# Clearing the batch-norm aggregate tile and regrouping the waits in both layer-norm statistics blocks of a pre-LN decoder layer

A Trainium2 kernel in raw Bass, reviewed for correctness before it was run.

## The reference

~~~python
import numpy as np
import jax
import jax.numpy as jnp
def _softmax(x, axis=-1):
    return jax.nn.softmax(x, axis=axis)
def _gelu(x):
    return jax.nn.gelu(x, approximate=True)
def _silu(x):
    return jax.nn.silu(x)
def _sigmoid(x):
    return jax.nn.sigmoid(x)
def _layernorm(x, axis=-1, eps=1e-05):
    m = jnp.mean(x, axis=axis, keepdims=True)
    v = jnp.var(x, axis=axis, keepdims=True)
    return (x - m) / jnp.sqrt(v + eps)
def _scatter_add(tgt, idx, src, axis=0):
    return tgt.at[idx].add(src)
def _segment_sum(src, seg, n):
    return jax.ops.segment_sum(src, seg, n)
kernel_name = 'mk_decoder_preln_d1_seqx_r4_574ece'
def setup_inputs(seed: int=0):
    np.random.seed(seed)
    _w = jnp.asarray
    def _rec_inputs():
        import jax
        import jax.numpy as jnp
        _rk = jax.random.key(seed)
        x = 7.22e-05 + 1 * jax.random.normal(jax.random.fold_in(_rk, 1), (32, 100, 512), jnp.float32)
        _lenS = 100 - jax.random.randint(jax.random.fold_in(_rk, 7), (32,), 0, max(1, 100 // 4) + 1, jnp.int32)
        _lenS2 = 361 - jax.random.randint(jax.random.fold_in(_rk, 8), (32,), 0, max(1, 361 // 4) + 1, jnp.int32)
        _ctx_512P = jax.random.normal(jax.random.fold_in(_rk, 11), (32, 16, 128), jnp.float32)
        _ctx_512c = jax.random.dirichlet(jax.random.fold_in(_rk, 511), 0.3 * jnp.ones((16,), jnp.float32), (32, 361))
        _ctx_512t = jnp.einsum('bsk,bkd->bsd', _ctx_512c, _ctx_512P)
        _ctx_512t = _ctx_512t * jax.lax.rsqrt(jnp.mean(jnp.square(_ctx_512t)) + 1e-12) * 0.953939
        ctx_512 = -0.000514642 + 1.00011 * (_ctx_512t + 0.3 * jax.random.normal(jax.random.fold_in(_rk, 611), (32, 361, 128), jnp.float32))
        return (x, ctx_512)
    x, ctx_512 = _rec_inputs()
    def _L0_attn_setup():
        import jax, jax.numpy as jnp
        import numpy as np
        EPS = 1e-06
        def rms_norm(x, scale):
            x32 = x.astype(jnp.float32)
            mean2 = jnp.mean(jnp.square(x32), axis=-1, keepdims=True)
            return x32 * jax.lax.rsqrt(mean2 + EPS) * scale
        key = jax.random.key(seed)
        ks = jax.random.split(key, 7)
        B, S, E, H, D = (2, 512, 512, 16, 128)
        w_std = 1.0 / np.sqrt(E)
        x = jax.random.normal(ks[0], (B, S, E), jnp.float32)
        wq = jax.random.normal(ks[1], (E, H, D), jnp.float32) * w_std
        wk = jax.random.normal(ks[2], (E, H, D), jnp.float32) * w_std
        wv = jax.random.normal(ks[3], (E, H, D), jnp.float32) * w_std
        wo = jax.random.normal(ks[4], (H, D, E), jnp.float32) * (1.0 / np.sqrt(H * D))
        q_scale = jnp.ones((D,), jnp.float32)
        k_scale = jnp.ones((D,), jnp.float32)
        return {'x': x, 'wq': wq, 'wk': wk, 'wv': wv, 'wo': wo, 'q_scale': q_scale, 'k_scale': k_scale}
    _L0_attn_all = _L0_attn_setup()
    _L0_attn_in = {k: v for k, v in _L0_attn_all.items() if k in ('wq', 'wk', 'wv', 'wo', 'q_scale', 'k_scale')}
    del _L0_attn_all
    def _L0_xattn_setup():
        import jax, jax.numpy as jnp
        import numpy as np
        B, S, H, NH, L = (2, 512, 512, 16, 128)
        HD = H // NH
        key = jax.random.key(seed)
        k1, k2, k3, k4, k5 = jax.random.split(key, 5)
        scale = 0.02
        return {'q': jax.random.normal(k1, (B, S, H), dtype=jnp.float32), 'latent_kv': jax.random.normal(k2, (B, S, L), dtype=jnp.float32), 'Wq': jax.random.normal(k3, (H, H), dtype=jnp.float32) * scale, 'Wkv_expand': jax.random.normal(k4, (2 * H, L), dtype=jnp.float32) * scale, 'Wout': jax.random.normal(k5, (H, H), dtype=jnp.float32) * scale}
    _L0_xattn_all = _L0_xattn_setup()
    _L0_xattn_in = {k: v for k, v in _L0_xattn_all.items() if k in ('Wq', 'Wkv_expand', 'Wout')}
    del _L0_xattn_all
    def _L0_ffn_setup():
        import jax, jax.numpy as jnp
        import numpy as np
        B, S, D = (4, 512, 512)
        DFF = 1408
        E, K, R = (8, 2, 16)
        SCALING = 32.0 / 16.0
        key = jax.random.key(seed)
        ks = jax.random.split(key, 12)
        s = lambda k, shape, scale: jax.random.normal(k, shape, dtype=jnp.float32) * scale
        return {'x': s(ks[0], (B, S, D), 1.0), 'Wg': s(ks[1], (DFF, D), 0.02), 'Wu': s(ks[2], (DFF, D), 0.02), 'Wd': s(ks[3], (D, DFF), 0.02), 'Wr': s(ks[4], (E, D), 0.02), 'Ag': s(ks[5], (E, R, D), 0.02), 'Bg': s(ks[6], (E, DFF, R), 0.02), 'Au': s(ks[7], (E, R, D), 0.02), 'Bu': s(ks[8], (E, DFF, R), 0.02), 'Ad': s(ks[9], (E, R, DFF), 0.02), 'Bd': s(ks[10], (E, D, R), 0.02)}
    _L0_ffn_all = _L0_ffn_setup()
    _L0_ffn_in = {k: v for k, v in _L0_ffn_all.items() if k in ('Wg', 'Wu', 'Wd', 'Wr', 'Ag', 'Bg', 'Au', 'Bu', 'Ad', 'Bd')}
    del _L0_ffn_all
    return {'x': x, 'ctx_512': ctx_512, 'L0_attn_wq': _L0_attn_in['wq'], 'L0_attn_wk': _L0_attn_in['wk'], 'L0_attn_wv': _L0_attn_in['wv'], 'L0_attn_wo': _L0_attn_in['wo'], 'L0_attn_q_scale': _L0_attn_in['q_scale'], 'L0_attn_k_scale': _L0_attn_in['k_scale'], 'L0_xattn_Wq': _L0_xattn_in['Wq'], 'L0_xattn_Wkv_expand': _L0_xattn_in['Wkv_expand'], 'L0_xattn_Wout': _L0_xattn_in['Wout'], 'L0_ffn_Wg': _L0_ffn_in['Wg'], 'L0_ffn_Wu': _L0_ffn_in['Wu'], 'L0_ffn_Wd': _L0_ffn_in['Wd'], 'L0_ffn_Wr': _L0_ffn_in['Wr'], 'L0_ffn_Ag': _L0_ffn_in['Ag'], 'L0_ffn_Bg': _L0_ffn_in['Bg'], 'L0_ffn_Au': _L0_ffn_in['Au'], 'L0_ffn_Bu': _L0_ffn_in['Bu'], 'L0_ffn_Ad': _L0_ffn_in['Ad'], 'L0_ffn_Bd': _L0_ffn_in['Bd']}
def reference(x, ctx_512, L0_attn_wq, L0_attn_wk, L0_attn_wv, L0_attn_wo, L0_attn_q_scale, L0_attn_k_scale, L0_xattn_Wq, L0_xattn_Wkv_expand, L0_xattn_Wout, L0_ffn_Wg, L0_ffn_Wu, L0_ffn_Wd, L0_ffn_Wr, L0_ffn_Ag, L0_ffn_Bg, L0_ffn_Au, L0_ffn_Bu, L0_ffn_Ad, L0_ffn_Bd):
    import jax
    import jax.numpy as jnp
    def _L0_attn_ref(x, wq, wk, wv, wo, q_scale, k_scale):
        import jax, jax.numpy as jnp
        import numpy as np
        EPS = 1e-06
        def rms_norm(x, scale):
            x32 = x.astype(jnp.float32)
            mean2 = jnp.mean(jnp.square(x32), axis=-1, keepdims=True)
            return x32 * jax.lax.rsqrt(mean2 + EPS) * scale
        q = jnp.einsum('bse,ehd->bshd', x, wq)
        k = jnp.einsum('bse,ehd->bshd', x, wk)
        v = jnp.einsum('bse,ehd->bshd', x, wv)
        qn = rms_norm(q, q_scale)
        kn = rms_norm(k, k_scale)
        scores = jnp.einsum('bqhd,bkhd->bhqk', qn, kn)
        attn = jax.nn.softmax(scores, axis=-1)
        out = jnp.einsum('bhqk,bkhd->bqhd', attn, v)
        return jnp.einsum('bqhd,hde->bqe', out, wo)
    def _L0_xattn_ref(q, latent_kv, Wq, Wkv_expand, Wout):
        import jax, jax.numpy as jnp
        import numpy as np
        B, S, H, NH, L = (2, 512, 512, 16, 128)
        HD = H // NH
        b, sq, _ = q.shape
        sk = latent_kv.shape[1]
        qp = q @ Wq.T
        kv = latent_kv @ Wkv_expand.T
        k, v = jnp.split(kv, 2, axis=-1)
        qh = qp.reshape(b, sq, NH, HD).transpose(0, 2, 1, 3)
        kh = k.reshape(b, sk, NH, HD).transpose(0, 2, 1, 3)
        vh = v.reshape(b, sk, NH, HD).transpose(0, 2, 1, 3)
        inv_sqrt_d = 1.0 / jnp.sqrt(jnp.float32(HD))
        scores = jnp.einsum('bhqd,bhkd->bhqk', qh, kh) * inv_sqrt_d
        causal = jnp.tril(jnp.ones((sq, sk), dtype=bool))
        scores = jnp.where(causal, scores, jnp.finfo(scores.dtype).min)
        attn = jax.nn.softmax(scores, axis=-1)
        out = jnp.einsum('bhqk,bhkd->bhqd', attn, vh)
        out = out.transpose(0, 2, 1, 3).reshape(b, sq, H)
        return out @ Wout.T
    def _L0_ffn_ref(x, Wg, Wu, Wd, Wr, Ag, Bg, Au, Bu, Ad, Bd):
        import jax, jax.numpy as jnp
        import numpy as np
        B, S, D = (4, 512, 512)
        DFF = 1408
        E, K, R = (8, 2, 16)
        SCALING = 32.0 / 16.0
        b, s, d = x.shape
        xf = x.reshape(-1, d)
        gate_base = xf @ Wg.T
        up_base = xf @ Wu.T
        base_out = jax.nn.silu(gate_base) * up_base @ Wd.T
        router_logits = xf @ Wr.T
        probs = jax.nn.softmax(router_logits.astype(jnp.float32), axis=-1)
        topw, topi = jax.lax.top_k(probs, K)
        topw = topw.astype(x.dtype)
        expert_w = jnp.sum(jax.nn.one_hot(topi, E, dtype=x.dtype) * topw[..., None], axis=1)
        def expert_step(acc, params):
            Ag_e, Bg_e, Au_e, Bu_e, Ad_e, Bd_e, we = params
            g_lora = xf @ Ag_e.T @ Bg_e.T * SCALING
            u_lora = xf @ Au_e.T @ Bu_e.T * SCALING
            h = jax.nn.silu(gate_base + g_lora) * (up_base + u_lora)
            d_delta = h @ Ad_e.T @ Bd_e.T * SCALING
            return (acc + d_delta * we[:, None], None)
        acc0 = jnp.zeros_like(base_out)
        acc, _ = jax.lax.scan(expert_step, acc0, (Ag, Bg, Au, Bu, Ad, Bd, expert_w.T))
        return (base_out + acc).reshape(b, s, d)
    x = x + _L0_attn_ref(_layernorm(x, axis=-1), L0_attn_wq, L0_attn_wk, L0_attn_wv, L0_attn_wo, L0_attn_q_scale, L0_attn_k_scale)
    x = x + _L0_xattn_ref(_layernorm(x, axis=-1), ctx_512, L0_xattn_Wq, L0_xattn_Wkv_expand, L0_xattn_Wout)
    x = x + _L0_ffn_ref(_layernorm(x, axis=-1), L0_ffn_Wg, L0_ffn_Wu, L0_ffn_Wd, L0_ffn_Wr, L0_ffn_Ag, L0_ffn_Bg, L0_ffn_Au, L0_ffn_Bu, L0_ffn_Ad, L0_ffn_Bd)
    return x
_drawn_inputs = setup_inputs
def setup_inputs(seed=0):
    import zlib
    import numpy as np
    out = dict(_drawn_inputs(seed))
    spreads = {'L0_attn_q_scale': (1.0, 0.2), 'L0_attn_k_scale': (1.0, 0.2)}
    factors = {'L0_xattn_Wq': 8.0,
     'L0_ffn_Wr': 8.0,
     'L0_ffn_Ag': 8.0,
     'L0_ffn_Bg': 8.0,
     'L0_ffn_Au': 8.0,
     'L0_ffn_Bu': 8.0,
     'L0_ffn_Ad': 8.0,
     'L0_ffn_Bd': 8.0,
     'L0_ffn_Wd': 55.868}
    for name, (base, spread) in spreads.items():
        noise = np.random.default_rng([zlib.crc32(name.encode()), seed]).standard_normal(out[name].shape)
        drawn = base * np.exp(spread * noise) if base else spread * noise
        out[name] = jnp.asarray(drawn.astype(out[name].dtype))
    for name, factor in factors.items():
        out[name] = (out[name] * factor).astype(out[name].dtype)
    return out
~~~

## The kernel before

This version passed the check below.

Parts that the change does not touch are left out, as marked.

~~~python
from contextlib import ExitStack
import numpy as np
import concourse.bass as bass
from concourse import mybir
ALU = mybir.AluOpType
ACT = mybir.ActivationFunctionType
AX = mybir.AxisListType
F32 = mybir.dt.float32
F16 = mybir.dt.float16
BF16 = mybir.dt.bfloat16
P = 128
S = 100
E = 512
KC = E // P
H = 16
D = 128
HG = 4
NHG = H // HG
GB = 5
X_SCALE = 16.0
W_SCALE = 64.0
V_SCALE = 8.0
F = 1408
FC = F // P
NE = 8
R = 16
L = 128
CD = E // H
CV_SCALE = 32.0
H_SCALE = 8.0
LORA = 2.0
MEM = 53200
# ... lines 33 to 50 left out
def decoder_layer(nc, x, wq, wk, wv, wo, q_scale, k_scale, ctxT_in, cwq, cwkv_in, cwo, wg, wu, wd,
                  ag, au, ad, bg, bu, bd, wr, x1, out):
    NB = x.shape[0] // S
    FULL, REST = NB // GB, NB % GB
    NT, TM = tiles_of(GB)
    GS = GB * S
    with ExitStack() as ctx:
        def sb(name, shape, dt):
            return ctx.enter_context(nc.sbuf_tensor(name, shape, dt))
        def sem(name):
            return ctx.enter_context(nc.semaphore(name))
# ... lines 62 to 100 left out
        pT = cut([HG, S])
        bst = cut([NT, 6])
        mv = cut([NT, 2])
        var = cut([NT])
        rstd = cut([NT])
# ... lines 106 to 159 left out
        ps = ctx.enter_context(nc.psum_tensor("ps", [P, 8, 512], F32))
        ps_qk, ps_T = ps[:, 0:2, :], ps[:, 2:4, :]
        ps_vw, ps_s, ps_pT, ps_o = (ps[:, b, :] for b in range(4, 8))
        names = ("ident0 ident half scales wld0 wld1 whi wlo qkl qks "
                 "xin xres bst mv var rstd xn lnT xhi xlo "
                 "qkp raw sq ss ms rr qkn qkT qTe kTe vp ve s mx sub exp den rden norm pTp pTe "
                 "o ohi olo w add x1")
        s = {n: sem("s_" + n) for n in names.split()}
        names = ("wld0 wld1 whi wlo wkv mask rank y ctx out bst mv var rstd yn lnT lnhi lnlo "
                 "qp qpe ck cke v ve sc mx sub exp den rden pT pTe pv on oT ohi olo w x2 "
                 "rl lg top rexp chain spread mT mTe a am ahi alo base gb sg0 ub lora gs us sgs "
# ... lines 171 to 173 left out
        N_STEP, N_QK = NHG * GB, NHG * NT
# ... lines 175 to 179 left out
        PIECES = [(m, hg) for hg in range(NHG) for m in range(4)]
        B_PIECES = []
# ... lines 182 to 202 left out
        GROUPS = FULL + (REST > 0)
        N_ALL_QK = FULL * NHG * NT + (NHG * tiles_of(REST)[0] if REST else 0)
        LINKS = 18
# ... lines 206 to 335 left out
        def _(act):
# ... lines 337 to 340 left out
            def group(g, nb):
                nt, tm = tiles_of(nb)
                proj, turn, _ = plans[nb]
                b_step, b_qk, b_t = g * N_STEP, g * N_QK, g * NT
                def take_raw(u):
                    act.wait_ge(s["qkp"], b_qk + u + 1)
                    act.wait_ge(s["qkT"], b_qk + max(u - 1, 0))
                    act.activation(qk[0:tm, u % 2, :, :], ps_qk[0:tm, :, :].rearrange(
                        "p a (h d) -> p (a h) d", d=D), ACT.Copy).then_inc(s["raw"], 1)
                def take_qT(u):
                    act.wait_ge(s["qkT"], b_qk + u + 1)
                    t = u % nt
                    act.activation(qkT[:, 0, :, t * tm:(t + 1) * tm],
                                   ps_T[:, 0, 0:HG * tm].rearrange("p (h t) -> p h t", h=HG),
                                   ACT.Copy, scale=qks[:, 2:3]).then_inc(s["qTe"], 1)
                for t in range(nt):
                    act.wait_ge(s["lnT"], b_t + t + 1)
                    act.activation(xT_hi[:, :, t * tm:(t + 1) * tm],
                                   ps_T[:, t % 2, 0:KC * tm].rearrange("p (c t) -> p c t", c=KC),
                                   ACT.Copy).then_inc(s["xhi"], 1)
                for u in range(nt):
                    take_raw(u)
                    if u:
                        take_qT(u - 1)
                for n in range(NHG * nb + 1):
                    if n:
                        act.wait_ge(s["pTp"], b_step + n)
                        act.wait_ge(s["o"], b_step + n - 1)
                        act.activation(pT[0:S, :, :], ps_pT[0:S, 0:HG * S].rearrange(
                            "p (h t) -> p h t", h=HG), ACT.Copy).then_inc(s["pTe"], 1)
                    if n < NHG * nb:
                        act.wait_ge(s["sub"], b_step + n + 1)
                        act.activation(probs[0:S, n % 2, :, :], probs[0:S, n % 2, :, :],
                                       ACT.Exp).then_inc(s["exp"], 1)
                        act.wait_ge(s["vp"], b_step + n + 1)
                        act.wait_ge(s["o"], b_step + max(n - 1, 0))
                        act.activation(v[0:S, n % 2, :], ps_vw[0:S, :], ACT.Copy,
                                       scale=V_SCALE / (X_SCALE * W_SCALE)).then_inc(s["ve"], 1)
                    if n:
                        b = (n - 1) % nb
                        act.wait_ge(s["o"], b_step + n)
                        act.activation(oT_hi[:, :, b * S:(b + 1) * S],
                                       ps_o[:, 0:HG * S].rearrange("p (h t) -> p h t", h=HG),
                                       ACT.Copy).then_inc(s["ohi"], 1)
                    for u in turn[n]:
                        take_qT(u)
                    for u in proj[n]:
                        take_raw(u)
            with act.Fori(0, FULL) as g:
                group(g, GB)
            if REST:
                group(FULL, REST)
            for n, (hi, _, _, chunks, width) in enumerate(B_PIECES):
                act.wait_ge(c[f"wld{n % 2}"], 16 * (n // 2 + 1))
                act.activation(hi, stage_b[:, n % 2, 0:chunks * width], ACT.Copy,
                               scale=W_SCALE).then_inc(c["whi"], 1)
            def layer(g, nb):
                nt, tm = tiles_of(nb)
                gs = nb * S
                def take_hi(k):
                    for t in range(nt):
                        act.wait_ge(c["lnT"], g * 2 * NT + k * nt + t + 1)
                        act.activation(yT_hi[:, :, t * tm:(t + 1) * tm],
                                       ps[:, 6 + t % 2, 0:KC * tm].rearrange(
                                           "p (c t) -> p c t", c=KC),
                                       ACT.Copy).then_inc(c["lnhi"], 1)
                take_hi(0)
                for m in range(KC):
                    act.wait_ge(c["qp"], g * KC + m + 1)
                    act.activation(qpT[:, m, 0:gs], ps[:, m, 0:gs], ACT.Copy,
                                   scale=float(CD) ** -0.5 / (X_SCALE * W_SCALE)
                                   ).then_inc(c["qpe"], 1)
                for b in range(nb):
                    act.wait_ge(c["v"], g * GB + b + 1)
                    act.activation(cv[0:S, b, :], ps[0:S, 6 + b % 2, :], ACT.Copy,
                                   scale=CV_SCALE).then_inc(c["ve"], 1)
                for b in range(nb + 2):
                    if b >= 2:
                        act.wait_ge(c["oT"], g * GB + b - 1)
                        act.activation(coT_hi[:, :, (b - 2) * S:(b - 1) * S],
                                       ps[:, 6 + b % 2, 0:KC * S].rearrange("p (c t) -> p c t", c=KC),
                                       ACT.Copy).then_inc(c["ohi"], 1)
                    for i in range(4):
                        if 1 <= b <= nb:
                            r = 4 * (b - 1) + i
                            act.wait_ge(c["pT"], g * 4 * GB + r + 1)
                            if r >= 2:
                                act.wait_ge(c["pv"], g * 4 * GB + r - 1)
                            act.activation(cpT[0:S, r % 2, :, :],
                                           ps[0:S, 4, 0:HG * S].rearrange("p (h t) -> p h t", h=HG),
                                           ACT.Copy).then_inc(c["pTe"], 1)
                        if b < nb:
                            act.wait_ge(c["sub"], g * 4 * GB + 4 * b + i + 1)
                            act.activation(cprobs[0:S, i, :, :], cprobs[0:S, i, :, :],
                                           ACT.Exp).then_inc(c["exp"], 1)
                take_hi(1)
                act.wait_ge(c["top"], g + 1)
                act.activation(rt["p"][0:tm, 0:nt, :], rt["p"][0:tm, 0:nt, :],
                               ACT.Exp).then_inc(c["rexp"], 1)
                for k in range(4):
                    act.wait_ge(c["mT"], g * 4 + k + 1)
                    act.activation(msk[:, k, 0:gs], ps[:, 2 + k % 2, 0:gs],
                                   ACT.Copy).then_inc(c["mTe"], 1)
                for i in range(4):
                    act.wait_ge(c["am"], g * 4 + i + 1)
                    act.activation(am_hi[:, i, 0:gs], tmp[:, i, 0:gs], ACT.Copy).then_inc(c["ahi"], 1)
                for j in range(FC):
                    def half_h(i, jj):
                        n = g * 3 * FC + 3 * jj + i + 1
                        act.wait_ge(c["h"], n)
                        if i == 0:
                            act.activation(hb_hi[:, jj, 0:gs], hh[:, 0, 0:gs],
                                           ACT.Copy).then_inc(c["hhi"], 1)
                        else:
                            if jj:
                                act.wait_ge(c["ad"], g * FC + jj)
                            act.activation(hs_hi[:, i - 1, 0:gs], hh[:, i, 0:gs],
                                           ACT.Copy).then_inc(c["hhi"], 1)
                    act.wait_ge(c["base"], g * 2 * FC + 2 * j + 1)
                    if j:
                        act.wait_ge(c["gs"], g * 2 * FC + 2 * j)
                    act.activation(gb[:, 0:gs], ps[:, 0, 0:gs], ACT.Copy).then_inc(c["gb"], 1)
                    if j:
                        act.wait_ge(c["h"], g * 3 * FC + 3 * (j - 1) + 1)
                    act.activation(gate[:, 0, 0:gs], ps[:, 0, 0:gs], ACT.Silu,
                                   scale=1 / (X_SCALE * W_SCALE)).then_inc(c["sg0"], 1)
                    if j:
                        half_h(1, j - 1)
                        half_h(2, j - 1)
                    act.wait_ge(c["base"], g * 2 * FC + 2 * j + 2)
                    if j:
                        act.wait_ge(c["us"], g * 2 * FC + 2 * j)
                    act.activation(ub[:, 0:gs], ps[:, 1, 0:gs], ACT.Copy,
                                   scale=H_SCALE / (X_SCALE * W_SCALE)).then_inc(c["ub"], 1)
                    half_h(0, j)
                    for i in (1, 2):
                        act.wait_ge(c["gs"], g * 2 * FC + 2 * j + i)
                        act.activation(gate[:, i, 0:gs], gate[:, i, 0:gs], ACT.Silu,
                                       scale=1 / (X_SCALE * W_SCALE)).then_inc(c["sgs"], 1)
                half_h(1, FC - 1)
                half_h(2, FC - 1)
                act.wait_ge(c["dsum"], g + 1)
                act.activation(d_hi[:, 0:gs], tmp[:, 0, 0:gs], ACT.Copy).then_inc(c["dhi"], 1)
            with act.Fori(0, FULL) as g:
                layer(g, GB)
            if REST:
                layer(FULL, REST)
        @block.vector
        def _(dve):
            dve.wait_ge(s["scales"], 32)
            dve.tensor_tensor(qks[:, 2:3], qks[:, 0:1], qks[:, 1:2], ALU.mult).then_inc(s["qks"], 1)
            for n, (m, hg) in enumerate(PIECES):
                dve.wait_ge(s["whi"], n + 1)
                dve.scalar_tensor_tensor(out=piece(m, hg, False), in0=stage_a[:, n % 2, :, :],
                                         scalar=W_SCALE, in1=piece(m, hg, True), op0=ALU.mult,
                                         op1=ALU.subtract).then_inc(s["wlo"], 1)
            def group(g, nb):
                nt, tm = tiles_of(nb)
                proj, turn, wo_at = plans[nb]
                b_step, b_qk, b_t = g * N_STEP, g * N_QK, g * NT
                def mean_square(u):
                    i = u % 2
                    dve.wait_ge(s["sq"], b_qk + u + 1)
                    dve.tensor_reduce(ss[0:tm, i, :], sq[0:tm, :, :], AX.X, ALU.add).then_inc(s["ss"], 1)
                    dve.wait_ge(s["ss"], b_qk + u + 1)
                    dve.tensor_scalar(ms[0:tm, i, :], ss[0:tm, i, :], 1.0 / D,
                                      1e-6 * (X_SCALE * W_SCALE) ** 2, ALU.mult,
                                      ALU.add).then_inc(s["ms"], 1)
                def scale_qk(u):
                    i = u % 2
                    dve.wait_ge(s["rr"], b_qk + u + 1)
                    dve.tensor_tensor(qk[0:tm, i, :, :], qk[0:tm, i, :, :],
                                      rr[0:tm, i, :].unsqueeze(2).to_broadcast([tm, 2 * HG, D]),
                                      ALU.mult).then_inc(s["qkn"], 1)
                def take_kT(u):
                    dve.wait_ge(s["qkT"], b_qk + u + 1)
                    t = u % nt
                    dve.tensor_copy(qkT[:, 1, :, t * tm:(t + 1) * tm],
                                    ps_T[:, 1, 0:HG * tm].rearrange("p (h t) -> p h t", h=HG)
                                    ).then_inc(s["kTe"], 1)
                def add_wo(w):
                    t = w % nt
                    dve.wait_ge(s["w"], b_qk + w + 1)
                    if w == 0:
                        dve.wait_ge(s["xres"], (g + 1) * 16)
                    dve.wait_ge(s["add"], b_qk + w)
                    dve.scalar_tensor_tensor(out=xres[0:tm, t, :], in0=ps_vw[0:tm, :],
                                             scalar=1.0 / (V_SCALE * W_SCALE), in1=xres[0:tm, t, :],
                                             op0=ALU.mult, op1=ALU.add).then_inc(s["add"], 1)
                dve.wait_ge(s["xin"], (g + 1) * 16)
                for t in range(nt):
                    dve.bn_stats(bst[0:tm, t, :], xin[0:tm, t, :]).then_inc(s["bst"], 1)
                for t in range(nt):
                    dve.wait_ge(s["bst"], b_t + t + 1)
                    dve.bn_aggr(mv[0:tm, t, :], bst[0:tm, t, :]).then_inc(s["mv"], 1)
                dve.wait_ge(s["mv"], b_t + nt)
                dve.tensor_scalar(var[0:tm, 0:nt], mv[0:tm, 0:nt, 1], 1e-5, 1 / X_SCALE ** 2, ALU.add,
                                  ALU.mult).then_inc(s["var"], 1)
                dve.wait_ge(s["rstd"], g + 1)
                for t in range(nt):
                    dve.tensor_scalar(xin[0:tm, t, :], xin[0:tm, t, :], mv[0:tm, t, 0:1],
                                      rstd[0:tm, t:t + 1], ALU.subtract,
                                      ALU.mult).then_inc(s["xn"], 1)
                for t in range(nt):
                    dve.wait_ge(s["xhi"], b_t + t + 1)
                    dve.tensor_tensor(xT_lo[:, :, t * tm:(t + 1) * tm],
                                      ps_T[:, t % 2, 0:KC * tm].rearrange("p (c t) -> p c t", c=KC),
                                      xT_hi[:, :, t * tm:(t + 1) * tm],
                                      ALU.subtract).then_inc(s["xlo"], 1)
                for u in range(nt):
                    mean_square(u)
                    scale_qk(u)
                    if u:
                        take_kT(u - 1)
                for n in range(NHG * nb + 1):
                    if n:
                        for w in wo_at[n - 1]:
                            add_wo(w)
                    if n < NHG * nb:
                        sc = ps_s[0:S, 0:HG * S].rearrange("p (h t) -> p h t", h=HG)
                        dve.wait_ge(s["s"], b_step + n + 1)
                        dve.tensor_reduce(mx[0:S, :], sc, AX.X, ALU.max).then_inc(s["mx"], 1)
                        dve.wait_ge(s["mx"], b_step + n + 1)
                        dve.wait_ge(s["pTp"], b_step + max(n - 1, 0))
                        dve.tensor_tensor(probs[0:S, n % 2, :, :], sc,
                                          mx[0:S, :].unsqueeze(2).to_broadcast([S, HG, S]),
                                          ALU.subtract).then_inc(s["sub"], 1)
                    for u in (proj[n - 1] if n else []):
                        mean_square(u)
                    if n < NHG * nb:
                        dve.wait_ge(s["exp"], b_step + n + 1)
                        dve.tensor_reduce(den[0:S, :], probs[0:S, n % 2, :, :], AX.X,
                                          ALU.add).then_inc(s["den"], 1)
                        dve.wait_ge(s["den"], b_step + n + 1)
                        dve.wait_ge(s["norm"], b_step + n)
                        dve.reciprocal(rden[0:S, :], den[0:S, :]).then_inc(s["rden"], 1)
                    for u in (proj[n - 1] if n else []):
                        scale_qk(u)
                    if n:
                        b = (n - 1) % nb
                        dve.wait_ge(s["ohi"], b_step + n)
                        dve.tensor_tensor(oT_lo[:, :, b * S:(b + 1) * S],
                                          ps_o[:, 0:HG * S].rearrange("p (h t) -> p h t", h=HG),
                                          oT_hi[:, :, b * S:(b + 1) * S],
                                          ALU.subtract).then_inc(s["olo"], 1)
                    for u in turn[n]:
                        take_kT(u)
                for w in wo_at[NHG * nb]:
                    add_wo(w)
            with dve.Fori(0, FULL) as g:
                group(g, GB)
            if REST:
                group(FULL, REST)
            for n, (hi, lo, _, chunks, width) in enumerate(B_PIECES):
                dve.wait_ge(c["whi"], n + 1)
                dve.scalar_tensor_tensor(out=lo, in0=stage_b[:, n % 2, 0:chunks * width],
                                         scalar=W_SCALE, in1=hi, op0=ALU.mult,
                                         op1=ALU.subtract).then_inc(c["wlo"], 1)
            def layer(g, nb):
                nt, tm = tiles_of(nb)
                gs = nb * S
                def norm_rows(k):
                    bst, mv, var, rstd = stats
                    n0 = g * 2 * NT + k * nt
                    for t in range(nt):
                        dve.bn_stats(bst[0:tm, t, :], y[0:tm, t, :]).then_inc(c["bst"], 1)
                    for t in range(nt):
                        dve.wait_ge(c["bst"], n0 + t + 1)
                        dve.bn_aggr(mv[0:tm, t, :], bst[0:tm, t, :]).then_inc(c["mv"], 1)
                    dve.wait_ge(c["mv"], n0 + nt)
                    dve.tensor_scalar(var[0:tm, 0:nt], mv[0:tm, 0:nt, 1], 1e-5, 1 / X_SCALE ** 2,
                                      ALU.add, ALU.mult).then_inc(c["var"], 1)
                    dve.wait_ge(c["rstd"], g * 2 + k + 1)
                    for t in range(nt):
                        dve.tensor_scalar(yn[0:tm, t, :], y[0:tm, t, :], mv[0:tm, t, 0:1],
                                          rstd[0:tm, t:t + 1], ALU.subtract,
                                          ALU.mult).then_inc(c["yn"], 1)
                    for t in range(nt):
                        dve.wait_ge(c["lnhi"], n0 + t + 1)
                        dve.tensor_tensor(yT_lo[:, :, t * tm:(t + 1) * tm],
                                          ps[:, 6 + t % 2, 0:KC * tm].rearrange(
                                              "p (c t) -> p c t", c=KC),
                                          yT_hi[:, :, t * tm:(t + 1) * tm],
                                          ALU.subtract).then_inc(c["lnlo"], 1)
                dve.wait_ge(c["y"], (g + 1) * 16)
                norm_rows(0)
                for m in range(KC):
                    dve.wait_ge(c["ck"], g * KC + m + 1)
                    dve.tensor_copy(ckT[:, m, 0:gs], ps[:, 4 + m % 2, 0:gs]).then_inc(c["cke"], 1)
                for b in range(nb + 2):
                    if b >= 2:
                        dve.wait_ge(c["ohi"], g * GB + b - 1)
                        dve.tensor_tensor(coT_lo[:, :, (b - 2) * S:(b - 1) * S],
                                          ps[:, 6 + b % 2, 0:KC * S].rearrange("p (c t) -> p c t", c=KC),
                                          coT_hi[:, :, (b - 2) * S:(b - 1) * S],
                                          ALU.subtract).then_inc(c["olo"], 1)
                    if b < nb:
                        for i in range(4):
                            n = g * 4 * GB + 4 * b + i
                            sc = ps[0:S, i, 0:HG * S].rearrange("p (h t) -> p h t", h=HG)
                            dve.wait_ge(c["sc"], n + 1)
                            dve.tensor_reduce(cmx[0:S, i, :], sc, AX.X, ALU.max).then_inc(c["mx"], 1)
                            if b:
                                dve.wait_ge(c["pT"], n - 3)
                            dve.wait_ge(c["mx"], n + 1)
                            dve.tensor_tensor(cprobs[0:S, i, :, :], sc,
                                              cmx[0:S, i, :].unsqueeze(2).to_broadcast([S, HG, S]),
                                              ALU.subtract).then_inc(c["sub"], 1)
                    if 1 <= b <= nb:
                        dve.wait_ge(c["pv"], g * 4 * GB + 4 * b)
                        dve.wait_ge(c["oT"], g * GB + max(b - 2, 0))
                        dve.tensor_tensor(on[0:S, :].rearrange("p (h d) -> p h d", h=H),
                                          ps[0:S, 5, :].rearrange("p (h d) -> p h d", h=H),
                                          crden[0:S, (b - 1) % 2, :].unsqueeze(2).to_broadcast(
                                              [S, H, CD]), ALU.mult).then_inc(c["on"], 1)
                    if b < nb:
                        for i in range(4):
                            dve.wait_ge(c["exp"], g * 4 * GB + 4 * b + i + 1)
                            dve.tensor_reduce(cden[0:S, b % 2, i::4], cprobs[0:S, i, :, :], AX.X,
                                              ALU.add).then_inc(c["den"], 1)
                        dve.wait_ge(c["den"], g * 4 * GB + 4 * b + 4)
                        dve.reciprocal(crden[0:S, b % 2, :], cden[0:S, b % 2, :]).then_inc(c["rden"], 1)
                        dve.wait_ge(c["rden"], g * GB + b + 1)
                for t in range(nt):
                    dve.wait_ge(c["w"], g * NT + t + 1)
                    dve.scalar_tensor_tensor(out=y[0:tm, t, :], in0=ps[0:tm, 6 + t % 2, :],
                                             scalar=1 / (CV_SCALE * W_SCALE), in1=y[0:tm, t, :],
                                             op0=ALU.mult, op1=ALU.add).then_inc(c["x2"], 1)
                dve.wait_ge(c["x2"], g * NT + nt)
                norm_rows(1)
                dve.wait_ge(c["rl"], g + 1)
                chain = [g * LINKS]
                def link(ins):
                    ins.then_inc(c["chain"], 1)
                    chain[0] = chain[0] + 1
                    dve.wait_ge(c["chain"], chain[0])
                def wide(name):
                    return col[name][0:tm, 0:nt].unsqueeze(2).to_broadcast([tm, nt, NE])
                lg, p, a, z = (rt[n][0:tm, 0:nt, :] for n in "lpab")
                link(dve.tensor_scalar(lg, ps[0:tm, 4, 0:nt * NE].rearrange("p (t e) -> p t e", e=NE),
                                       1 / (X_SCALE * W_SCALE), None, ALU.mult))
                link(dve.tensor_reduce(col["m"][0:tm, 0:nt], lg, AX.X, ALU.max))
                dve.tensor_tensor(p, lg, wide("m"), ALU.subtract).then_inc(c["top"], 1)
                dve.wait_ge(c["rexp"], g + 1)
                link(dve.tensor_reduce(col["d"][0:tm, 0:nt], p, AX.X, ALU.add))
                link(dve.reciprocal(col["r"][0:tm, 0:nt], col["d"][0:tm, 0:nt]))
                link(dve.tensor_tensor(p, p, wide("r"), ALU.mult))
                for k, w in enumerate(("w1", "w2")):
                    link(dve.tensor_reduce(col[w][0:tm, 0:nt], p, AX.X, ALU.max))
                    link(dve.tensor_tensor(a, p, wide(w), ALU.is_equal))
                    link(dve.tensor_tensor(a, a, rank[0:tm, 0:nt, :], ALU.mult))
                    link(dve.tensor_reduce(col["m"][0:tm, 0:nt], a, AX.X, ALU.max))
                    link(dve.tensor_tensor(sel[0:tm, k, 0:nt, :], a, wide("m"), ALU.is_equal))
                    link(dve.tensor_tensor(sel[0:tm, 2 + k, 0:nt, :], sel[0:tm, k, 0:nt, :], wide(w),
                                           ALU.mult))
                    if k == 0:
                        link(dve.scalar_tensor_tensor(out=p, in0=sel[0:tm, 0, 0:nt, :], scalar=-2.0,
                                                      in1=p, op0=ALU.mult, op1=ALU.add))
                for k in range(4):
                    dve.tensor_copy(spread[0:tm, 0:nt, k, :, :],
                                    sel[0:tm, k, 0:nt, :].unsqueeze(3).to_broadcast([tm, nt, NE, R])
                                    ).then_inc(c["spread"], 1)
                for i in range(4):
                    if i == 0:
                        dve.wait_ge(c["mTe"], g * 4 + 4)
                        dve.wait_ge(c["a"], g * 2 + 2)
                    dve.scalar_tensor_tensor(out=tmp[:, i, 0:gs], in0=ps[:, i // 2, 0:gs],
                                             scalar=X_SCALE * LORA / (X_SCALE * W_SCALE),
                                             in1=msk[:, i % 2, 0:gs], op0=ALU.mult,
                                             op1=ALU.mult).then_inc(c["am"], 1)
                for i in range(4):
                    dve.wait_ge(c["ahi"], g * 4 + i + 1)
                    dve.tensor_tensor(am_lo[:, i, 0:gs], tmp[:, i, 0:gs], am_hi[:, i, 0:gs],
                                      ALU.subtract).then_inc(c["alo"], 1)
                def lo_h(i, j):
                    dve.wait_ge(c["hhi"], g * 3 * FC + 3 * j + i + 1)
                    hi = hb_hi[:, j, 0:gs] if i == 0 else hs_hi[:, i - 1, 0:gs]
                    lo = hb_lo[:, j, 0:gs] if i == 0 else hs_lo[:, i - 1, 0:gs]
                    dve.tensor_tensor(lo, hh[:, i, 0:gs], hi, ALU.subtract).then_inc(c["hlo"], 1)
                for j in range(FC):
                    if j:
                        lo_h(1, j - 1)
                        lo_h(2, j - 1)
                    for i in (1, 2):
                        dve.wait_ge(c["lora"], g * 4 * FC + 4 * j + 2 * i)
                        dve.wait_ge(c["gb"], g * FC + j + 1)
                        if j:
                            dve.wait_ge(c["h"], g * 3 * FC + 3 * (j - 1) + i + 1)
                        dve.tensor_tensor(gate[:, i, 0:gs], ps[:, 2 * i, 0:gs], gb[:, 0:gs],
                                          ALU.add).then_inc(c["gs"], 1)
                        dve.wait_ge(c["ub"], g * FC + j + 1)
                        dve.scalar_tensor_tensor(out=up[:, i - 1, 0:gs], in0=ps[:, 2 * i + 1, 0:gs],
                                                 scalar=H_SCALE / (X_SCALE * W_SCALE),
                                                 in1=ub[:, 0:gs], op0=ALU.mult,
                                                 op1=ALU.add).then_inc(c["us"], 1)
                        if i == 1:
                            lo_h(0, j)
                lo_h(1, FC - 1)
                lo_h(2, FC - 1)
                dve.wait_ge(c["ad"], g * FC + FC)
                for i in range(2):
                    dve.scalar_tensor_tensor(out=tmp[:, i, 0:gs], in0=ps[:, 6 + i, 0:gs],
                                             scalar=LORA / W_SCALE, in1=msk[:, 2 + i, 0:gs],
                                             op0=ALU.mult, op1=ALU.mult).then_inc(c["dt"], 1)
                dve.wait_ge(c["dt"], g * 2 + 2)
                dve.tensor_tensor(tmp[:, 0, 0:gs], tmp[:, 0, 0:gs], tmp[:, 1, 0:gs],
                                  ALU.add).then_inc(c["dsum"], 1)
                dve.wait_ge(c["dhi"], g + 1)
                dve.tensor_tensor(d_lo[:, 0:gs], tmp[:, 0, 0:gs], d_hi[:, 0:gs],
                                  ALU.subtract).then_inc(c["dlo"], 1)
                for t in range(nt):
                    dve.wait_ge(c["yp"], g * NT + t + 1)
                    dve.scalar_tensor_tensor(out=y[0:tm, t, :], in0=ps[0:tm, t, :],
                                             scalar=1 / (H_SCALE * W_SCALE), in1=y[0:tm, t, :],
                                             op0=ALU.mult, op1=ALU.add).then_inc(c["add"], 1)
            with dve.Fori(0, FULL) as g:
                layer(g, GB)
            if REST:
                layer(FULL, REST)
        @block.tensor
        def _(pe):
            pe.wait_ge(s["ident"], 1)
            pe.wait_ge(s["wlo"], len(PIECES))
            def three(out_ap, pairs, first=True):
                mm = None
                for i, (ah, al, bh, bl) in enumerate(pairs):
                    pe.matmul(out_ap, ah, bh, start=(i == 0), stop=False)
                    pe.matmul(out_ap, ah, bl, start=False, stop=False)
                    mm = pe.matmul(out_ap, al, bh, start=False, stop=(i == len(pairs) - 1))
                return mm
            def group(g, nb):
                nt, tm = tiles_of(nb)
                proj, turn, wo_at = plans[nb]
                b_step, b_qk, b_t = g * N_STEP, g * N_QK, g * NT
                def project_qk(u):
                    hg, t = u // nt, u % nt
                    if hg == 0:
                        pe.wait_ge(s["xlo"], b_t + t + 1)
                    pe.wait_ge(s["raw"], b_qk + u)
                    for m in range(2):
                        mm = three(ps_qk[0:tm, m, :], [
                            (xT_hi[:, c, t * tm:(t + 1) * tm], xT_lo[:, c, t * tm:(t + 1) * tm],
                             wqkv_hi[:, c, m, hg * 512:(hg + 1) * 512],
                             wqkv_lo[:, c, m, hg * 512:(hg + 1) * 512]) for c in range(KC)])
                    mm.then_inc(s["qkp"], 1)
                def turn_qk(u):
                    pe.wait_ge(s["qkn"], b_qk + u + 1)
                    pe.wait_ge(s["qTe"], b_qk + u)
                    pe.wait_ge(s["kTe"], b_qk + u)
                    for m in range(2):
                        for h in range(HG):
                            mm = pe.transpose(ps_T[:, m, h * tm:(h + 1) * tm],
                                              qk[0:tm, u % 2, m * HG + h, :], ident[0:tm, 0:tm])
# ... lines 794 to 805 left out
                for t in range(nt):
                    pe.wait_ge(s["xn"], b_t + t + 1)
                    if t >= 2:
                        pe.wait_ge(s["xlo"], b_t + t - 1)
                    for c in range(KC):
                        mm = pe.transpose(ps_T[:, t % 2, c * tm:(c + 1) * tm],
# ... lines 812 to 1023 left out
def kernel(x, ctx_512, L0_attn_wq, L0_attn_wk, L0_attn_wv, L0_attn_wo, L0_attn_q_scale,
# ... lines 1025 to 1030 left out
    B = x.shape[0]
# ... lines 1032 to 1056 left out
    args = [nc.dram_tensor(f"in_{n}", a.shape, F32, kind="ExternalInput").ap()
            for n, a in laid.items()]
    args.append(nc.dram_tensor("x1", (B * S, E), F32, kind="Internal").ap())
    args.append(nc.dram_tensor("out", (B * S, E), F32, kind="ExternalOutput").ap())
# ... lines 1061 to 1064 left out
~~~

## The change

Both layer-norm statistics blocks on the vector engine now zero the whole `mv` tile before `bn_aggr` fills it with mean and variance, so each trip starts from a known state. The per-tile waits on `bst` become one wait for all `nt` tiles, placed before the clear, and the aggregations then issue back to back. The same edit is made in the self-attention `group` and in `norm_rows`, which serves the cross-attention and FFN norms. The result should be unchanged.

~~~diff
--- before.py
+++ after.py
@@ -529,10 +529,11 @@
                                              op0=ALU.mult, op1=ALU.add).then_inc(s["add"], 1)
                 dve.wait_ge(s["xin"], (g + 1) * 16)
                 for t in range(nt):
                     dve.bn_stats(bst[0:tm, t, :], xin[0:tm, t, :]).then_inc(s["bst"], 1)
+                dve.wait_ge(s["bst"], b_t + nt)
+                dve.memset(mv[0:tm, 0:nt, :], 0.0)
                 for t in range(nt):
-                    dve.wait_ge(s["bst"], b_t + t + 1)
                     dve.bn_aggr(mv[0:tm, t, :], bst[0:tm, t, :]).then_inc(s["mv"], 1)
                 dve.wait_ge(s["mv"], b_t + nt)
                 dve.tensor_scalar(var[0:tm, 0:nt], mv[0:tm, 0:nt, 1], 1e-5, 1 / X_SCALE ** 2, ALU.add,
                                   ALU.mult).then_inc(s["var"], 1)
@@ -603,10 +604,11 @@
                     bst, mv, var, rstd = stats
                     n0 = g * 2 * NT + k * nt
                     for t in range(nt):
                         dve.bn_stats(bst[0:tm, t, :], y[0:tm, t, :]).then_inc(c["bst"], 1)
+                    dve.wait_ge(c["bst"], n0 + nt)
+                    dve.memset(mv[0:tm, 0:nt, :], 0.0)
                     for t in range(nt):
-                        dve.wait_ge(c["bst"], n0 + t + 1)
                         dve.bn_aggr(mv[0:tm, t, :], bst[0:tm, t, :]).then_inc(c["mv"], 1)
                     dve.wait_ge(c["mv"], n0 + nt)
                     dve.tensor_scalar(var[0:tm, 0:nt], mv[0:tm, 0:nt, 1], 1e-5, 1 / X_SCALE ** 2,
                                       ALU.add, ALU.mult).then_inc(c["var"], 1)
~~~

## The check

The check is the build for the chip, then a run in the instruction-level simulator with its race detector on. The run must end, and the outputs must be finite and agree with the reference within bounds. The ways it can end:

A. it passes
B. a data race: two accesses to the same memory (SBUF, PSUM or DRAM) that nothing orders, a PSUM bank conflict among them
C. a semaphore race: a wait that different increments can meet, or an increment or clear that is not ordered with a wait and can change what the wait sees
D. deadlock or hang: instructions wait on each other for ever, whether the build finds the cycle, the simulator stops, or the run times out
E. NaN or inf turns up in an output or on the way
F. wrong values: finite, but they differ from the reference by more than the check allows
G. a read of memory that was never written or still holds another tile's data, or an access out of bounds
H. the build refuses the kernel: no space, an operand or instruction that the hardware rules do not allow, or a check of the builder such as low-precision accumulation
I. the chip stops the program with an error

## The review, before the run

The change touches one tile per block, `mv`, and one wait per block, on `bst`. Everything is issued by the vector engine.

**Counts on `bst`.** In `group`, each trip adds `nt` increments and the wait is `b_t + nt`.
- A full trip has 500 rows, so `nt` = 4 and `b_t = g * NT`.
- With 32 batches, FULL = 6 and REST = 2. The tail starts at 24, adds its own `nt`, and waits for 24 + `nt`.
- In `norm_rows`, `n0 = g * 2 * NT + k * nt` and the wait is `n0 + nt`, which matches for k = 0 and 1.

The hoisted wait is stronger than the old `t + 1` waits, so the `bst` read by `bn_aggr` stays ordered. No other engine's increment is needed to meet it, so there is no deadlock. `bst` and `mv` keep their single incrementer.

**`mv` against the previous trip.** The last readers are the normalising `tensor_scalar` instructions, which take `mv[0:tm, t, 0:1]` as a pointer scalar. Before the next clear, the engine waits on `xhi` (or `lnhi`) for every t. That comes from ACT after `lnT`, which PE raises after waiting for `xn`; the second layer's chain has the same form. So the new `memset` cannot overtake an old read, and this also holds from `norm_rows(0)` to `norm_rows(1)`.

**`mv` against later readers.** `var` is computed after `dve.wait_ge(s["mv"], b_t + nt)`, so every `bn_aggr` has completed.

**`mv` inside the trip: the doubtful place.** `dve.memset(mv[0:tm, 0:nt, :], 0.0)` writes `nt` × 2 floats per partition, 8 in a full trip. The next instruction, `dve.bn_aggr(mv[0:tm, t, :], ...)` with t = 0, writes the first two of those floats. The following ones overwrite the rest.
- The `memset` carries no `then_inc`, and no wait stands between it and `bn_aggr`.
- The `bst` wait cannot order them, because it is satisfied by instructions before the `memset`.
- The `mv` wait comes after all the aggregations.

Only issue order on one queue separates two writes to the same bytes.

Does issue order count? The Trainium skill's "VectorE: DVE Perf Modes" says the pipeline drain is no data-visibility fence: a same-engine read-after-write without a semaphore returns stale data. It reports no measurement for two writes. On silicon the later write probably lands last, because the queue is FIFO.

A race detector that asks for a completed first access before the second starts would report the pair. The rest of the vector code is written to that stricter rule:
- the `link` helper waits after each step;
- `mx`, `ss`, `den`, `dt` and `x2` each have an explicit same-engine wait.

No visible vector instruction writes over another's output without an intervening wait chain. The nearest loose case is `den`, rewritten after `reciprocal` read it. It is covered through `sub` → `exp`, given in-order completion. The accumulating matmuls do go unsynchronised on PE, but PSUM accumulation is a special case and does not settle it for the vector engine.

**Other checks.**
- Shapes: `mv[0:tm, 0:nt, :]` lies inside `[NT, 2]`, and fp32 memset to SBUF is an ordinary instruction. No new space is used.
- Values: if the writes land in order, all cleared floats are replaced and the numerics are identical. If simulated in issue order, there is no NaN or stale value.
- PSUM, DRAM and DMA are untouched.

The least trustworthy place is the `memset` → `bn_aggr` pair, which appears in both blocks. The first occurrence, in `group(0)`, would be reported first. Incrementing a semaphore on the `memset` and waiting for it would close it, as would dropping the redundant clear.

The remaining doubt is whether the detector exempts two writes from one in-order engine.

A 0.33, B 0.62, C 0.01, D 0.01, E 0.005, F 0.01, G 0.005, H 0.01, I 0.00

Forecast: B

## The result

The version failed with a data race.

~~~text
RaceCondition: Single-core race (core 0)
WRITE(mem) without proper synchronization with prior op WRITE(mem) which is DVE instruction #22, but this WRITE is only synchronized with DVE instructions through #21.
Prior Instruction I-2437 : DVE Memset wait:S[s_bst]>=R[DVE_tmp_2434] out=[dt.float32@mem_set+50724:[[53200, 125], [1, 8]]] mode=Const constant=0 
Current Instruction I-2438 : DVE BNStatsAggregate out=[dt.float32@mem_set+50724:[[53200, 125], [1, 2]]] in=[dt.float32@mem_set+50700:[[53200, 125], [1, 6]]]  update:S[s_mv]++1
~~~

## The repair

A later version passed the same check. Against the failing version:

~~~diff
--- before.py
+++ after.py
@@ -525,19 +525,19 @@
                         dve.wait_ge(s["xres"], (g + 1) * 16)
                     dve.wait_ge(s["add"], b_qk + w)
                     dve.scalar_tensor_tensor(out=xres[0:tm, t, :], in0=ps_vw[0:tm, :],
                                              scalar=1.0 / (V_SCALE * W_SCALE), in1=xres[0:tm, t, :],
                                              op0=ALU.mult, op1=ALU.add).then_inc(s["add"], 1)
                 dve.wait_ge(s["xin"], (g + 1) * 16)
                 for t in range(nt):
                     dve.bn_stats(bst[0:tm, t, :], xin[0:tm, t, :]).then_inc(s["bst"], 1)
                 dve.wait_ge(s["bst"], b_t + nt)
-                dve.memset(mv[0:tm, 0:nt, :], 0.0)
+                dve.memset(var[0:tm, 0:nt], 0.0)
                 for t in range(nt):
                     dve.bn_aggr(mv[0:tm, t, :], bst[0:tm, t, :]).then_inc(s["mv"], 1)
                 dve.wait_ge(s["mv"], b_t + nt)
                 dve.tensor_scalar(var[0:tm, 0:nt], mv[0:tm, 0:nt, 1], 1e-5, 1 / X_SCALE ** 2, ALU.add,
                                   ALU.mult).then_inc(s["var"], 1)
                 dve.wait_ge(s["rstd"], g + 1)
                 for t in range(nt):
                     dve.tensor_scalar(xin[0:tm, t, :], xin[0:tm, t, :], mv[0:tm, t, 0:1],
                                       rstd[0:tm, t:t + 1], ALU.subtract,
@@ -600,19 +600,19 @@
             def layer(g, nb):
                 nt, tm = tiles_of(nb)
                 gs = nb * S
                 def norm_rows(k):
                     bst, mv, var, rstd = stats
                     n0 = g * 2 * NT + k * nt
                     for t in range(nt):
                         dve.bn_stats(bst[0:tm, t, :], y[0:tm, t, :]).then_inc(c["bst"], 1)
                     dve.wait_ge(c["bst"], n0 + nt)
-                    dve.memset(mv[0:tm, 0:nt, :], 0.0)
+                    dve.memset(var[0:tm, 0:nt], 0.0)
                     for t in range(nt):
                         dve.bn_aggr(mv[0:tm, t, :], bst[0:tm, t, :]).then_inc(c["mv"], 1)
                     dve.wait_ge(c["mv"], n0 + nt)
                     dve.tensor_scalar(var[0:tm, 0:nt], mv[0:tm, 0:nt, 1], 1e-5, 1 / X_SCALE ** 2,
                                       ALU.add, ALU.mult).then_inc(c["var"], 1)
                     dve.wait_ge(c["rstd"], g * 2 + k + 1)
                     for t in range(nt):
                         dve.tensor_scalar(yn[0:tm, t, :], y[0:tm, t, :], mv[0:tm, t, 0:1],
                                           rstd[0:tm, t:t + 1], ALU.subtract,
~~~

## Which parts matter

Each of these was run through the same check:

- only the part of the repair at lines 534 to 534 (from `dve.memset(mv[0:tm, 0:nt, :], 0.0)`) of the failing version: failed with a data race, as before
- only the part of the repair at lines 609 to 609 (from `dve.memset(mv[0:tm, 0:nt, :], 0.0)`) of the failing version: failed with a data race, as before

## Why

**The fault.** In both statistics blocks the change writes two instructions back to back onto the same bytes:

`dve.memset(mv[0:tm, 0:nt, :], 0.0)`
`dve.bn_aggr(mv[0:tm, t, :], bst[0:tm, t, :]).then_inc(s["mv"], 1)`

The `memset` has no `then_inc`, and no wait stands between the two. The only wait nearby, `dve.wait_ge(s["bst"], b_t + nt)`, comes before the `memset`. It is met by the `bn_stats` increments, so it says nothing about the `memset` having finished. The wait on `s["mv"]` comes after all the aggregations.

**How the message arises.** A full group has GS = 500 rows, held as 4 tiles of 125 partitions. The `bst` tile is 4 × 6 = 24 floats and starts at 50700, so `mv` starts at 50724.
- The `memset` writes `[1, 8]` at 50724, which is all of `mv`.
- The aggregate writes `[1, 2]` at 50724 from `[1, 6]` at 50700. That is t = 0 of `group`, as the names `s_bst` and `s_mv` confirm.

The numbers can be counted out. The vector block issues:
- one `tensor_tensor` for `qks`;
- 16 `scalar_tensor_tensor` for `PIECES` (4 head groups × 4 pieces);
- four `bn_stats`.

That makes 21 instructions, and the `memset` is #22, on the first trip of the `Fori`. The wait reaches exactly the fourth `bn_stats`, which is "synchronized with DVE instructions through #21". The detector does not accept issue order on the vector engine as an order between these two writes.

**The repair.** Both clears now target `var` instead of `mv`. Each trip then writes `mv` only through the `bn_aggr` calls, which touch disjoint pairs of floats, so the unordered pair is gone.

The `memset` still has no semaphore, and `var` is still written twice per trip. The second writer, however, is the `tensor_scalar` after `dve.wait_ge(s["mv"], b_t + nt)`. The aggregations that raise `mv` are issued after the `memset` on the same engine. The detector's wording treats a wait as covering every instruction of that engine up to the one waited for, so the `mv` wait covers the clear. `norm_rows` works the same way with `c["mv"]`.

For the detector this orders the two writes, because a wait that it counts as covering the clear now stands between them. On a chip that order rests on the `memset` being finished when the later `bn_aggr` raises `mv`, which the run does not test. The new clear does no work of its own, since `tensor_scalar` rewrites all of `var[0:tm, 0:nt]`.

**Which lines matter.** Both changed lines are needed. With only line 534 changed, or only line 609, the check still failed with a data race, so each block has its own fault. The hoisted `bst` waits remain in the passing version and are not the cause.

**Other repairs, not run.**
- Delete the clear.
- Raise a semaphore on the `memset` and wait for it before `bn_aggr`.
- Move the `memset` ahead of the `bn_stats` loop, where the `bst` wait would cover it.

**Not settled.** The message text of the two partial runs is not printed, so the pair each reported is inferred. The aggregations for t = 1 to 3 also overwrite cleared floats with no new wait. Only the first pair was reported.

## On a chip

The evidence does not settle whether a chip would be harmed: if the writes land in issue order, `bn_aggr` replaces every cleared float and the result is unchanged, while a `memset` landing late would leave zeros in the mean and variance. The Trainium skill's "VectorE: DVE Perf Modes" says that the drain after an operation does not make a same-engine read-after-write safe without a semaphore, but it gives no measurement for two writes.

## The review in hindsight

The review named the failing pair, the block that would report first and the letter. The deciding step was separating what each wait covers: "The `bst` wait cannot order them, because it is satisfied by instructions before the `memset`", together with "The `mv` wait comes after all the aggregations". The tool message says the same thing as "only synchronized with DVE instructions through #21".

It left 0.33 on a pass because of the open question whether "the detector exempts two writes from one in-order engine". The run answers that, for this pair on the vector engine, it does not. The surrounding code pointed that way, as the review noted: `link`, `mx`, `ss` and `den` all wait on their own engine. Those waits stand before reads of the result, so they did not settle the case of two writes.

Its two proposed repairs were not run. The repair that passed moved the clear to `var`, whose next writer sits behind the existing `mv` wait.

## What to carry to other kernels

When a clear or initialising write is added in front of an instruction that overwrites the same bytes, look for a wait placed between them that cannot be met until the clear, or a later instruction of its engine, has raised the semaphore. A wait placed before the clear cannot cover the clear, and here the detector did not take issue order on the vector engine as synchronisation, even for two writes. The detector accepted the clear of `var` without its own semaphore because a later `bn_aggr` on the same engine raises `mv` and the next writer of `var` waits for it. Before relying on such a later increment elsewhere, check that its arrival means the earlier write has finished; an increment on a nop or on another DMA may not show that. Where the same edit is made in two blocks, repair both: either one alone still failed.
